# A change to a kernel

A Trainium2 kernel in raw Bass. Each change is traced through the code before it is run; then its result is given, and at the end why.

## The inputs

From the reference program:

~~~python
kernel_name = 'mk_adj_preln_d2_adj_r2_b61508'
_drawn_inputs = setup_inputs
def setup_inputs(seed: int=0):
    np.random.seed(seed)
    _w = jnp.asarray
    def _rec_inputs():
        import jax
        import jax.numpy as jnp
        _gk = jax.random.key(seed)
        x = -0.0003929 + 0.9999 * jax.random.normal(jax.random.fold_in(_gk, 1), (32, 256, 256), jnp.float32)
        _a = jax.random.bernoulli(jax.random.fold_in(_gk, 2), 0.0078125, (32, 256, 256))
        _a = jnp.logical_or(_a, jnp.eye(256, dtype=bool))
        _af = _a.astype(jnp.float32)
        _af = _af * jax.random.uniform(jax.random.fold_in(_gk, 3), (32, 256, 256), jnp.float32, 0.05, 1)
        adj = _af
        return (x, adj)
    x, adj = _rec_inputs()
    def _L0_gnn_setup():
        import jax, jax.numpy as jnp
        import numpy as np
        EPS = 1e-06
        key = jax.random.key(seed)
        k1, k2, k3 = jax.random.split(key, 3)
        B, N, F, O = (8, 2048, 256, 256)
        x = jax.random.normal(k1, (B, N, F), dtype=jnp.float32)
        adj = jax.random.uniform(k2, (B, N, N), dtype=jnp.float32)
        W = jax.random.normal(k3, (O, 2 * F), dtype=jnp.float32) * (1.0 / np.sqrt(2 * F))
        return {'x': x, 'adj': adj, 'W': W}
    _L0_gnn_all = _L0_gnn_setup()
    _L0_gnn_in = {k: v for k, v in _L0_gnn_all.items() if k in ('W',)}
    del _L0_gnn_all
    def _L1_gnn_setup():
        import jax, jax.numpy as jnp
        import numpy as np
        EMBED_DIM = 256
        NUM_HEADS = 8
        HEAD_DIM = EMBED_DIM // NUM_HEADS
        SCALE = HEAD_DIM ** (-0.5)
        B, S = (16, 512)
        key = jax.random.key(seed)
        ks = jax.random.split(key, 12)
        init = lambda k, shape: jax.random.normal(k, shape, dtype=jnp.float32) * EMBED_DIM ** (-0.5)
        return {'x': jax.random.normal(ks[0], (B, S, EMBED_DIM), dtype=jnp.float32), 'adj_matrix': jax.random.uniform(ks[1], (B, S, S), dtype=jnp.float32), 'bond_matrix': jax.random.uniform(ks[2], (B, S, S), dtype=jnp.float32), 'Wq': init(ks[3], (EMBED_DIM, EMBED_DIM)), 'bq': jnp.zeros((EMBED_DIM,), jnp.float32), 'Wk': init(ks[4], (EMBED_DIM, EMBED_DIM)), 'bk': jnp.zeros((EMBED_DIM,), jnp.float32), 'Wv': init(ks[5], (EMBED_DIM, EMBED_DIM)), 'bv': jnp.zeros((EMBED_DIM,), jnp.float32), 'Wo': init(ks[6], (EMBED_DIM, EMBED_DIM)), 'bo': jnp.zeros((EMBED_DIM,), jnp.float32), 'seq_len': S}
    _L1_gnn_all = _L1_gnn_setup()
    _L1_gnn_in = {k: v for k, v in _L1_gnn_all.items() if k in ('Wq', 'bq', 'Wk', 'bk', 'Wv', 'bv', 'Wo', 'bo')}
    del _L1_gnn_all
    return {'x': x, 'adj': adj, 'L0_gnn_W': _L0_gnn_in['W'], 'L1_gnn_Wq': _L1_gnn_in['Wq'], 'L1_gnn_bq': _L1_gnn_in['bq'], 'L1_gnn_Wk': _L1_gnn_in['Wk'], 'L1_gnn_bk': _L1_gnn_in['bk'], 'L1_gnn_Wv': _L1_gnn_in['Wv'], 'L1_gnn_bv': _L1_gnn_in['bv'], 'L1_gnn_Wo': _L1_gnn_in['Wo'], 'L1_gnn_bo': _L1_gnn_in['bo']}
def setup_inputs(seed=0):
    import zlib
    import numpy as np
    out = dict(_drawn_inputs(seed))
    spreads = {'L1_gnn_bq': (0.0, 0.8),
     'L1_gnn_bk': (0.0, 0.8),
     'L1_gnn_bv': (0.0, 0.1),
     'L1_gnn_bo': (0.0, 0.1)}
    factors = {'L1_gnn_Wq': 8.0, 'L1_gnn_Wk': 8.0}
    for name, (base, spread) in spreads.items():
        noise = np.random.default_rng([zlib.crc32(name.encode()), seed]).standard_normal(out[name].shape)
        drawn = base * np.exp(spread * noise) if base else spread * noise
        out[name] = jnp.asarray(drawn.astype(out[name].dtype))
    for name, factor in factors.items():
        out[name] = (out[name] * factor).astype(out[name].dtype)
    return out
~~~

## The kernel

This version passes the check below. Parts that the changes do not touch are left out, as marked.

~~~python
from contextlib import ExitStack
import concourse.bass as bass
from concourse import mybir
ALU = mybir.AluOpType
ACT = mybir.ActivationFunctionType
F32 = mybir.dt.float32
F32R = mybir.dt.float32r
P = 128
N = 256
F = 256
T = N // P
H = 8
D = F // H
G = P // D
LN_EPS = 1e-5
DEG_EPS = 1e-6
SCALE2 = 2.0 * float(D) ** -0.5
LOWEST = -3.0e38
PARTS = ((0, 0), (0, 1), (1, 0))
K_LO, K_HI, Q_HI, Q_LO = range(4)
STACK = ((K_HI, Q_HI), (K_LO, Q_HI), (K_HI, Q_LO))
STACK_ROWS = D * len(STACK)
STACK_INC = 16 * len(STACK)
AHEAD, BEHIND = 4, 3
FIRST_PAIR = 2
def shifted(i, by):
    return (i[0], i[1] + by)
def wait_count(eng, sem, i, per=1, more=0):
    j, c = i
    fixed = per * c + more
    if isinstance(j, int):
        if fixed > 0:
            eng.wait_ge(sem, fixed)
    else:
        assert 2 * per * FIRST_PAIR + fixed > 0
        eng.wait_ge(sem, j * (2 * per) + fixed)
def wait_dma(eng, sems, i, inc=16):
    j, c = i
    sem, fixed = sems[c % 2], inc * (c // 2 + 1)
    if isinstance(j, int):
        if fixed > 0:
            eng.wait_ge(sem, fixed)
    else:
        assert inc * FIRST_PAIR + fixed > 0
        eng.wait_ge(sem, j * inc + fixed)
def pass_waits(eng, s_passed):
    eng.sem_inc(s_passed, 1)
def batch_of(dram, i):
    return dram[i[0] * 2 + i[1]]
def build(nc, x, adjq, adjt, w0, wq, wk, wv, wo, bq, bk, bv, bo, out):
    B = x.shape[0]
    assert B % 2 == 0 and B >= 16 and N == 2 * P and F == 2 * P
    with ExitStack() as ctx:
        def sb(name, shape, dt=F32):
            return ctx.enter_context(nc.sbuf_tensor(name, shape, dt))
        def ps(name):
            return ctx.enter_context(nc.psum_tensor(name, [P, T, 256], F32))
        def sem(name):
            return ctx.enter_context(nc.semaphore(name))
        def sems(name):
            return [sem(f"{name}_of_parity{p}") for p in range(2)]
        w_raw = sb("w_raw", [P, 12, 256])
        w_hi, w_lo = sb("w_hi", [P, 12, 256], F32R), sb("w_lo", [P, 12, 256], F32R)
        W = (w_hi, w_lo)
        W0, WQ, WK, WV, WO = 0, 4, 6, 8, 10
        bq_sb, bk_sb, bv_sb = (sb(n, [P, T]) for n in ("bq_sb", "bk_sb", "bv_sb"))
        bv_wide = sb("bv_wide", [P, T, P])
# ... lines 68 to 73 left out
        adjt_sb = [sb(f"adjt_sb{p}", [P, T, N]) for p in range(2)]
# ... lines 75 to 78 left out
        var1, var2 = sb("var1", [P, T]), sb("var2", [P, T])
        rstd1, rstd2 = sb("rstd1", [P, T]), sb("rstd2", [P, T])
        y1, y2 = sb("y1", [P, T, F]), sb("y2", [P, T, F])
        at = (sb("at_hi", [P, T, N], F32R), sb("at_lo", [P, T, N], F32R))
        h1t = (sb("h1t_hi", [P, T, N], F32R), sb("h1t_lo", [P, T, N], F32R))
        nbr_in = (sb("nbr_in_hi", [P, T, F], F32R), sb("nbr_in_lo", [P, T, F], F32R))
        deg, deg_max, deg_inv = sb("deg", [P, T]), sb("deg_max", [P, T]), sb("deg_inv", [P, T])
        self_part = sb("self_part", [P, T, F])
        l0_sum = sb("l0_sum", [P, T, F])
        x1 = [sb(f"x1_{p}", [P, T, F]) for p in range(2)]
        x1_biased = [sb(f"x1_biased{p}", [P, T, F]) for p in range(2)]
        h2t = (sb("h2t_hi", [P, T, N], F32R), sb("h2t_lo", [P, T, N], F32R))
        kq = [sb(f"kq{p}", [P, 4, T, N], F32R) for p in range(2)]
        kq_stack = [sb(f"kq_stack{p}", [STACK_ROWS, G, 2, T, N], F32R) for p in range(2)]
        v_sb = [sb(f"v_sb{p}", [P, T, F]) for p in range(2)]
# ... lines 94 to 96 left out
        probs = [sb(f"probs{p}", [P, T, N]) for p in range(2)]
        attn = [sb(f"attn{p}", [P, T, N]) for p in range(2)]
        attn_t = sb("attn_t", [P, H, T, N])
        ctxt = (sb("ctxt_hi", [P, T, N], F32R), sb("ctxt_lo", [P, T, N], F32R))
        out_sb = [sb(f"out_sb{p}", [P, T, F]) for p in range(2)]
        ps_s = [ps("ps_s0"), ps("ps_s1")]
        ps_t = [ps("ps_t0"), ps("ps_t1")]
        ps_ctx = ps("ps_ctx")
        ps_front = [ps(f"ps_front{r}") for r in range(3)]
        s_weights_first, s_weights = sem("s_weights_first"), sem("s_weights")
        s_x, s_adjt, s_adjq, s_mask = sems("s_x"), sems("s_adjt"), sems("s_adjq"), sems("s_mask")
        s_stored = sems("s_stored")
# ... lines 109 to 112 left out
        s_w_hi, s_w_lo = sem("s_w_hi"), sem("s_w_lo")
# ... lines 114 to 123 left out
        s_ctx_hi, s_ctx_lo = sem("s_ctx_hi"), sem("s_ctx_lo")
        s_out, s_added = sem("s_out"), sem("s_added")
        s_stats1, s_mv1, s_var1 = sem("s_stats1"), sem("s_mv1"), sem("s_var1")
        s_rstd1, s_y1 = sem("s_rstd1"), sem("s_y1")
        s_at_hi, s_at_lo = sem("s_at_hi"), sem("s_at_lo")
        s_y1t, s_h1t_hi, s_h1t_lo = sem("s_y1t"), sem("s_h1t_hi"), sem("s_h1t_lo")
        s_nbr_in, s_nbr_in_hi, s_nbr_in_lo = sem("s_nbr_in"), sem("s_nbr_in_hi"), sem("s_nbr_in_lo")
        s_self, s_self_copied = sem("s_self"), sem("s_self_copied")
        s_nbr = sem("s_nbr")
        s_deg, s_deg_max, s_deg_inv = sem("s_deg"), sem("s_deg_max"), sem("s_deg_inv")
        s_l0_sum, s_x1 = sem("s_l0_sum"), sem("s_x1")
# ... lines 135 to 137 left out
        s_y2t, s_h2t_hi, s_h2t_lo = sem("s_y2t"), sem("s_h2t_hi"), sem("s_h2t_lo")
        s_q, s_q_hi, s_q_lo = sem("s_q"), sem("s_q_hi"), sem("s_q_lo")
        s_k, s_k_hi, s_k_lo = sem("s_k"), sem("s_k_hi"), sem("s_k_lo")
        s_v, s_v_copied = sem("s_v"), sem("s_v_copied")
        block = ctx.enter_context(nc.Block())
        def there(i, by=0):
            return not isinstance(i[0], int) or 0 <= i[1] + by < B
        def at_start(i, c):
            return isinstance(i[0], int) and i[1] == c
        def head_there(i, g):
            return there(i, g // H)
        def run(eng, iteration):
            last_pair = (B - 2 - AHEAD) // 2
            for c in range(-AHEAD, 2 * FIRST_PAIR):
                iteration((0, c))
            with eng.Fori(FIRST_PAIR, last_pair + 1) as j:
                iteration((j, 0))
                iteration((j, 1))
            for c in range(2 * last_pair + 2, B + BEHIND):
                iteration((0, c))
        @block.sync
        def _(sp):
            def load_weights():
                for dst, src in ((w_raw[:, W0:WQ, :], w0), (bv_sb[:, :], bv)):
                    sp.dma_start(dst, src).then_inc(s_weights_first, 16)
                for dst, src in ((w_raw[:, WO:WO + T, :], wo), (bo_row[:, :], bo), (w_raw[:, WQ:WQ + T, :], wq),
                                 (w_raw[:, WK:WK + T, :], wk), (w_raw[:, WV:WV + T, :], wv),
                                 (bq_sb[:, :], bq), (bk_sb[:, :], bk)):
                    sp.dma_start(dst, src).then_inc(s_weights, 16)
            def stack(m, g):
                for r, (k_part, q_part) in enumerate(STACK):
                    sp.dma_start(kq_stack[m[1] % 2][D * r:D * r + D, g, :, :, :].bitcast(F32),
                                 kq[m[1] % 2][D * g:D * g + D, k_part:q_part + 1:q_part - k_part, :, :].bitcast(F32))\
                      .then_inc(s_stack[g][m[1] % 2], 16)
            def iteration(i):
                if there(i, 3):
                    m = shifted(i, 3)
                    wait_count(sp, s_x1, m, 1, -1)
                    pass_waits(sp, s_passed)
                    sp.dma_start(x_sb[m[1] % 2][:, :, :], batch_of(x, m)).then_inc(s_x[m[1] % 2], 16)
                if there(i):
                    m = i
                    stack(m, 1)
                if there(i, 2):
                    m = shifted(i, 2)
                    wait_dma(sp, s_mask, shifted(m, -2))
                    pass_waits(sp, s_passed)
                    wait_count(sp, s_deg, m, 1, -1)
                    pass_waits(sp, s_passed)
                    sp.dma_start(adjq_sb[m[1] % 2][:, :, :], batch_of(adjq, m)).then_inc(s_adjq[m[1] % 2], 16)
                if there(i, -3):
                    m = shifted(i, -3)
                    wait_count(sp, s_added, m, 1, 1)
                    pass_waits(sp, s_passed)
                    sp.dma_start(batch_of(out, m), out_sb[m[1] % 2][:, :, :]).then_inc(s_stored[m[1] % 2], 16)
                if there(i, 3):
                    m = shifted(i, 3)
                    wait_count(sp, s_at_lo, m, 1, -1)
                    pass_waits(sp, s_passed)
                    sp.dma_start(adjt_sb[m[1] % 2][:, :, :], batch_of(adjt, m)).then_inc(s_adjt[m[1] % 2], 16)
                    if at_start(m, 0):
                        load_weights()
                if there(i):
                    m = i
                    stack(m, 2)
                if there(i, 1):
                    m = shifted(i, 1)
                    wait_dma(sp, s_adjq, m)
                    pass_waits(sp, s_passed)
                    wait_count(sp, s_masked, m, H, -H)
                    pass_waits(sp, s_passed)
                    sp.dma_start(mask[m[1] % 2][:, :, :], adjq_sb[m[1] % 2][:, :, :]).then_inc(s_mask[m[1] % 2], 16)
                if there(i):
                    m = i
                    stack(m, 3)
                if there(i, 1):
                    m = shifted(i, 1)
                    wait_count(sp, s_scores, m, H, -H)
                    pass_waits(sp, s_passed)
                    for s_part in (s_q_hi, s_q_lo, s_k_hi, s_k_lo):
                        wait_count(sp, s_part, m, 1, 1)
                        pass_waits(sp, s_passed)
                    stack(m, 0)
# ... lines 221 to 224 left out
        def _(pe):
            mm = nc.tensor.matmul
            def product(dst, stationary, moving, first_s=0, first_m=0):
                for o in range(T):
                    for c in range(T):
                        for n, (a, b) in enumerate(PARTS):
                            last = mm(dst[:, o, :], stationary[a][:, first_s + c, o * P:o * P + P],
                                      moving[b][:, first_m + c, :],
                                      start=(c == 0 and n == 0), stop=(c == T - 1 and n == len(PARTS) - 1))
                return last
            def transposed(dst, src):
                for f in range(T):
                    for t in range(T):
                        last = nc.tensor.transpose(dst[:, f, t * P:t * P + P], src[:, t, f * P:f * P + P], ident[:, :])
                return last
            def bank_read(eng, *readers):
                for s_reader, m in readers:
                    if there(m):
                        wait_count(eng, s_reader, m, 1, 1)
                        return
            def scores(i, g):
                p, ft, j = (i[1] + g // H) % 2, g % H // G, g % G
                wait_count(pe, s_masked, i, H, g - 1)
                if ft == 0:
                    wait_dma(pe, s_stack[j], shifted(i, g // H), STACK_INC)
                for t in range(T):
                    last = mm(ps_s[g % 2][:, t, :], kq_stack[p][:, j, 1, ft, t * P:t * P + P],
                              kq_stack[p][:, j, 0, ft, :],
                              start=True, stop=True)
                last.then_inc(s_scores, 1)
            def attn_transposed(i, g):
                wait_count(pe, s_attn, i, H, g + 1)
                wait_count(pe, s_attn_copied, i, H, g - 1)
                transposed(ps_t[g % 2], attn[g % 2]).then_inc(s_attn_t, 1)
            def context(i, ft):
                for c in range(T):
                    for j in range(G):
                        h = G * ft + j
                        last = mm(ps_ctx[D * j:D * j + D, ft, :], v_sb[i[1] % 2][:, c, D * h:D * h + D],
                                  attn_t[:, h, c, :], start=(c == 0), stop=(c == T - 1))
                return last
            def output_bias():
                pe.wait_ge(s_consts, 2)
                pe.wait_ge(s_weights, 16 * 7)
                pe.wait_ge(s_bv_wide, 1)
                for c in range(T):
                    mm(ps_ctx[:, 0, :], bv_wide[:, c, :], w_raw[:, WO + c, :], start=(c == 0), stop=False)
                mm(ps_ctx[:, 0, :], ones_row[:, :], bo_row[:, :], start=False, stop=True)\
                  .then_inc(s_bias_ready, 1)
            pe.wait_ge(s_ident, 2)
            def iteration(i):
                for g in range(H):
                    if head_there(i, g + 1):
                        scores(i, g + 1)
                    if g == 0 and there(i, -2):
                        m = shifted(i, -2)
                        wait_count(pe, s_ctx_lo, m, 1, 1)
                        bank_read(pe, (s_self_copied, shifted(m, 4)),
                                      (s_v_copied, shifted(m, 2)),
                                      (s_added, shifted(m, -1)))
                        product(ps_front[0], ctxt, W, first_m=WO).then_inc(s_out, 1)
                    if g == 1 and there(i, 3):
                        m = shifted(i, 3)
                        wait_count(pe, s_y1, m, 1, 1)
                        bank_read(pe, (s_k_lo, shifted(m, -2)),
                                      (s_h2t_lo, shifted(m, -2)),
                                      (s_h1t_lo, shifted(m, -1)))
                        transposed(ps_front[2], y1).then_inc(s_y1t, 1)
                    if g == 4 and there(i, -1):
                        m = shifted(i, -1)
                        wait_count(pe, s_attn_copied, m, H, H)
                        context(m, 1).then_inc(s_ctx, 1)
                    if g == 5 and there(i, 3):
                        m = shifted(i, 3)
                        if at_start(m, 0):
                            pe.wait_ge(s_w_lo, 1)
                        wait_count(pe, s_h1t_lo, m, 1, 1)
                        bank_read(pe, (s_v_copied, shifted(m, -2)),
                                      (s_added, shifted(m, -5)),
                                      (s_self_copied, shifted(m, -1)))
                        product(ps_front[0], h1t, W, first_m=W0).then_inc(s_self, 1)
                    if g == 7 and there(i, 2):
                        m = shifted(i, 2)
                        if at_start(m, 0):
                            pe.wait_ge(s_w_hi, 2)
                            pe.wait_ge(s_w_lo, 2)
                        wait_count(pe, s_h2t_lo, m, 1, 1)
                        bank_read(pe, (s_nbr_in_lo, shifted(m, 1)), (s_l0_sum, m), (s_q_lo, shifted(m, -1)))
                        product(ps_front[1], W, h2t, first_s=WQ).then_inc(s_q, 1)
                        wait_count(pe, s_h2t_lo, m, 1, 1)
                        bank_read(pe, (s_h2t_lo, m), (s_h1t_lo, shifted(m, 1)), (s_k_lo, shifted(m, -1)))
                        product(ps_front[2], W, h2t, first_s=WK).then_inc(s_k, 1)
                    if head_there(i, g - 3):
                        attn_transposed(i, g - 3)
                    if g == 0 and there(i, 2):
                        m = shifted(i, 2)
                        if at_start(m, 0):
                            output_bias()
                        wait_count(pe, s_nbr_in_lo, m, 1, 1)
                        wait_count(pe, s_at_hi, m, 1, 1)
                        wait_count(pe, s_at_lo, m, 1, 1)
                        bank_read(pe, (s_q_lo, shifted(m, -1)), (s_nbr_in_lo, m), (s_l0_sum, shifted(m, -1)))
                        product(ps_front[1], at, nbr_in).then_inc(s_nbr, 1)
                    if g == 1 and there(i, 1):
                        m = shifted(i, 1)
                        wait_count(pe, s_h2t_lo, m, 1, 1)
                        bank_read(pe, (s_added, shifted(m, -3)),
                                      (s_self_copied, shifted(m, 1)),
                                      (s_v_copied, shifted(m, -1)))
                        product(ps_front[0], h2t, W, first_m=WV).then_inc(s_v, 1)
                    if g == 2 and there(i, -1):
                        m = shifted(i, -1)
                        wait_count(pe, s_attn_copied, m, H, G)
                        wait_count(pe, s_v_copied, m, 1, 1)
                        wait_count(pe, s_ctx_lo, m, 1, 0)
                        if at_start(m, 0):
                            pe.wait_ge(s_bias_copied, 1)
                        context(m, 0).then_inc(s_ctx_half, 1)
                    if g == 4 and there(i, 3):
                        m = shifted(i, 3)
                        if at_start(m, 0):
                            pe.wait_ge(s_w_hi, 1)
                            pe.wait_ge(s_w_lo, 1)
                        wait_count(pe, s_h1t_lo, m, 1, 1)
                        bank_read(pe, (s_l0_sum, shifted(m, -1)),
                                      (s_q_lo, shifted(m, -2)),
                                      (s_nbr_in_lo, shifted(m, -1)))
                        product(ps_front[1], h1t, W, first_m=W0 + T).then_inc(s_nbr_in, 1)
                    if g == 4 and there(i, 2):
                        m = shifted(i, 2)
                        wait_count(pe, s_y2, m, 1, 1)
                        bank_read(pe, (s_h1t_lo, shifted(m, 1)),
                                      (s_k_lo, shifted(m, -1)),
                                      (s_h2t_lo, shifted(m, -1)))
                        transposed(ps_front[2], y2).then_inc(s_y2t, 1)
            run(pe, iteration)
        @block.scalar
        def _(act):
            copy = ACT.Copy
            act.wait_ge(s_weights_first, 16 * 2)
            nc.scalar.activation(w_hi[:, :WQ, :], w_raw[:, :WQ, :], copy).then_inc(s_w_hi, 1)
            def exponentials(i, g):
                p = g % 2
                wait_count(act, s_negmax, i, H, g + 1)
                wait_count(act, s_attn, i, H, g - 1)
                for t in range(T):
                    last = nc.scalar.activation(probs[p][:, t, :], masked[p][:, t, :], ACT.Exp,
                                                bias=neg_max[:, p, t:t + 1], scale=SCALE2,
                                                accum_out=row_sum[:, p, t:t + 1])
                last.then_inc(s_exp, 1)
            def attn_copy(i, g):
                wait_count(act, s_attn_t, i, H, g + 1)
                used = shifted(i, g // H)
                wait_count(act, s_ctx if g % H >= G else s_ctx_half, used, 1, 0)
                nc.scalar.activation(attn_t[:, g % H, :, :], ps_t[g % 2][:, :, :], copy)\
                  .then_inc(s_attn_copied, 1)
            def iteration(i):
                for g in range(H):
                    if head_there(i, g - 4):
                        attn_copy(i, g - 4)
                    if g == 4 and there(i, -1):
                        m = shifted(i, -1)
                        wait_count(act, s_ctx, m, 1, 1)
                        wait_count(act, s_out, m, 1, 0)
                        nc.scalar.activation(ctxt[0][:, :, :], ps_ctx[:, :, :], copy).then_inc(s_ctx_hi, 1)
                    if g == 4 and there(i, 1):
                        m = shifted(i, 1)
                        wait_count(act, s_v, m, 1, 1)
                        wait_count(act, s_ctx, m, 1, -1)
                        nc.scalar.activation(v_sb[m[1] % 2][:, :, :], ps_front[0][:, :, :], copy)\
                          .then_inc(s_v_copied, 1)
                    if g == 6 and there(i, 3):
                        m = shifted(i, 3)
                        wait_count(act, s_self, m, 1, 1)
                        wait_count(act, s_l0_sum, m, 1, 0)
                        nc.scalar.activation(self_part[:, :, :], ps_front[0][:, :, :], copy)\
                          .then_inc(s_self_copied, 1)
                    if g == 7 and there(i, 2):
                        m = shifted(i, 2)
                        wait_count(act, s_k, m, 1, 1)
                        for f in range(T):
                            last = nc.scalar.activation(kq[m[1] % 2][:, K_HI, f, :], ps_front[2][:, f, :],
                                                        ACT.Identity, bias=bk_sb[:, f:f + 1])
                        last.then_inc(s_k_hi, 1)
                    if head_there(i, g):
                        exponentials(i, g)
                    if g == 1 and there(i, 3):
                        m = shifted(i, 3)
                        wait_count(act, s_y1t, m, 1, 1)
                        wait_count(act, s_self, m, 1, 0)
                        nc.scalar.activation(h1t[0][:, :, :], ps_front[2][:, :, :], ACT.Relu)\
                          .then_inc(s_h1t_hi, 1)
                        if at_start(m, 0):
                            act.wait_ge(s_weights, 16 * 7)
                            nc.scalar.activation(w_hi[:, WQ:, :], w_raw[:, WQ:, :], copy).then_inc(s_w_hi, 1)
                    if g == 4 and there(i, 3):
                        m = shifted(i, 3)
                        wait_count(act, s_nbr_in, m, 1, 1)
                        wait_count(act, s_nbr, m, 1, 0)
                        nc.scalar.activation(nbr_in[0][:, :, :], ps_front[1][:, :, :], copy)\
                          .then_inc(s_nbr_in_hi, 1)
                    if g == 4 and there(i, 2):
                        m = shifted(i, 2)
                        wait_count(act, s_y2t, m, 1, 1)
                        wait_count(act, s_v, m, 1, 0)
                        nc.scalar.activation(h2t[0][:, :, :], ps_front[2][:, :, :], ACT.Relu)\
                          .then_inc(s_h2t_hi, 1)
                    if g == 6 and there(i, 2):
                        m = shifted(i, 2)
                        if at_start(m, 0):
                            act.wait_ge(s_bias_ready, 1)
                            nc.scalar.activation(out_bias[:, :], ps_ctx[:, 0, :], copy)\
                              .then_inc(s_bias_copied, 1)
                        wait_count(act, s_q, m, 1, 1)
                        for head in range(G):
                            wait_dma(act, s_stack[head], shifted(m, -2), STACK_INC)
# ... lines 441 to 446 left out
        def _(dve):
            v = nc.vector
            f32 = lambda ap: ap.bitcast(F32)
            def statistics(m, src, stats, mv, s_stats, s_mv):
                for t in range(T):
                    last = v.bn_stats(stats[:, t, :], src[:, t, :])
                last.then_inc(s_stats, 1)
                wait_count(dve, s_stats, m, 1, 1)
                pass_waits(dve, s_passed)
                for t in range(T):
                    last = v.bn_aggr(mv[:, t, :], stats[:, t, :])
                last.then_inc(s_mv, 1)
            def normalised(dst, src, mv, rstd):
                for t in range(T):
                    last = v.tensor_scalar(dst[:, t, :], src[:, t, :], mv[:, t, 0:1], rstd[:, t:t + 1],
                                           ALU.subtract, ALU.mult)
                return last
            def masked_scores(i, g):
                p, m = g % 2, (i[1] + g // H) % 2
                wait_count(dve, s_scores, i, H, g + 1)
                wait_count(dve, s_exp, i, H, g - 1)
                if g % H == 0:
                    wait_dma(dve, s_mask, shifted(i, g // H))
                pass_waits(dve, s_passed)
                for t in range(T):
                    last = v.tensor_tensor_reduce(out=masked[p][:, t, :], in0=ps_s[p][:, t, :], in1=mask[m][:, t, :],
                                                  scale=1.0, scalar=LOWEST, op0=ALU.mult, op1=ALU.max,
                                                  accum_out=row_max[:, p, t:t + 1])
                last.then_inc(s_masked, 1)
            def inverse_sums(i, g):
                p = g % 2
                wait_count(dve, s_exp, i, H, g + 1)
                wait_count(dve, s_attn, i, H, g - 1)
                v.reciprocal(inv_sum[:, p, :], row_sum[:, p, :]).then_inc(s_inv, 1)
            def iteration(i):
                for g in range(H):
# ... lines 483 to 513 left out
                    if g == 2 and there(i, 3):
                        m = shifted(i, 3)
                        if at_start(m, 0):
# ... lines 517 to 520 left out
                            v.tensor_tensor(w_lo[:, :WQ, :], w_raw[:, :WQ, :], f32(w_hi[:, :WQ, :]), ALU.subtract)\
                              .then_inc(s_w_lo, 1)
                        wait_count(dve, s_h1t_hi, m, 1, 1)
                        v.scalar_tensor_tensor(h1t[1][:, :, :], ps_front[2][:, :, :], 0.0, f32(h1t[0][:, :, :]),
                                               ALU.max, ALU.subtract).then_inc(s_h1t_lo, 1)
                    if g == 3 and there(i, 2):
                        m = shifted(i, 2)
                        wait_count(dve, s_rstd2, m, 1, 1)
                        wait_count(dve, s_y2t, m, 1, 0)
                        normalised(y2, x1[m[1] % 2], mv2, rstd2).then_inc(s_y2, 1)
                    if g == 4 and there(i, 4):
                        m = shifted(i, 4)
# ... lines 533 to 536 left out
                    if g == 5 and there(i, 3):
                        m = shifted(i, 3)
                        wait_count(dve, s_nbr_in_hi, m, 1, 1)
                        v.tensor_tensor(nbr_in[1][:, :, :], ps_front[1][:, :, :], f32(nbr_in[0][:, :, :]), ALU.subtract)\
                         .then_inc(s_nbr_in_lo, 1)
                        if at_start(m, 0):
                            dve.wait_ge(s_w_hi, 2)
                            v.tensor_tensor(w_lo[:, WQ:, :], w_raw[:, WQ:, :], f32(w_hi[:, WQ:, :]), ALU.subtract)\
                              .then_inc(s_w_lo, 1)
                    if g == 5 and there(i, 2):
                        m = shifted(i, 2)
                        wait_count(dve, s_h2t_hi, m, 1, 1)
                        v.scalar_tensor_tensor(h2t[1][:, :, :], ps_front[2][:, :, :], 0.0, f32(h2t[0][:, :, :]),
                                               ALU.max, ALU.subtract).then_inc(s_h2t_lo, 1)
                    if g == 5 and there(i, -1):
                        m = shifted(i, -1)
                        wait_count(dve, s_ctx_hi, m, 1, 1)
                        v.tensor_tensor(ctxt[1][:, :, :], ps_ctx[:, :, :], f32(ctxt[0][:, :, :]), ALU.subtract)\
                         .then_inc(s_ctx_lo, 1)
                    if g == 5 and there(i, 3):
                        m = shifted(i, 3)
# ... lines 558 to 589 left out
        def _(pool):
# ... lines 591 to 598 left out
            def negative_maxima(i, g):
                p = g % 2
                wait_count(pool, s_masked, i, H, g + 1)
                pass_waits(pool, s_passed)
                gp.tensor_scalar(neg_max[:, p, :], row_max[:, p, :], -SCALE2, 0.0, ALU.mult, ALU.add)\
                  .then_inc(s_negmax, 1)
            def normalised_attention(i, g):
                p = g % 2
                wait_count(pool, s_inv, i, H, g + 1)
                wait_count(pool, s_attn_t, i, H, g - 1)
                pass_waits(pool, s_passed)
                for t in range(T):
                    last = gp.tensor_scalar(attn[p][:, t, :], probs[p][:, t, :], inv_sum[:, p, t:t + 1], 0.0,
                                            ALU.mult, ALU.add)
                last.then_inc(s_attn, 1)
            def iteration(i):
                for g in range(H):
                    if g == 3 and there(i, 3):
                        m = shifted(i, 3)
                        wait_dma(pool, s_adjt, m)
                        wait_count(pool, s_nbr, m, 1, 0)
                        pass_waits(pool, s_passed)
                        gp.tensor_scalar(at[0][:, :, :], adjt_sb[m[1] % 2][:, :, :], 1.0, 0.0, ALU.mult, ALU.add)\
                          .then_inc(s_at_hi, 1)
                    if g == 4 and there(i, 2):
                        m = shifted(i, 2)
                        wait_count(pool, s_mv2, m, 1, 1)
                        wait_count(pool, s_y2, m, 1, 0)
                        pass_waits(pool, s_passed)
                        gp.tensor_scalar(var2[:, :], mv2[:, :, 1], LN_EPS, 0.0, ALU.add, ALU.add)\
                          .then_inc(s_var2, 1)
                        wait_count(pool, s_var2, m, 1, 1)
                        gp.tensor_tensor(rstd2[:, :], var2[:, :], minus_half[:, :], ALU.pow)\
                          .then_inc(s_rstd2, 1)
                    if g == 5 and there(i, 3):
                        m = shifted(i, 3)
                        wait_count(pool, s_at_hi, m, 1, 1)
                        gp.tensor_tensor(at[1][:, :, :], adjt_sb[m[1] % 2][:, :, :], at[0][:, :, :].bitcast(F32),
                                         ALU.subtract).then_inc(s_at_lo, 1)
                    if head_there(i, g - 2):
                        normalised_attention(i, g - 2)
                    if head_there(i, g):
                        negative_maxima(i, g)
                    if g == 1 and there(i):
                        m = i
                        wait_count(pool, s_x1, m, 1, 1)
                        wait_count(pool, s_added, m, 1, -1)
                        if at_start(m, 0):
                            pool.wait_ge(s_bias_copied, 1)
                        gp.tensor_tensor(x1_biased[m[1] % 2][:, :, :], x1[m[1] % 2][:, :, :],
                                         out_bias[:, :].unsqueeze(1).to_broadcast([P, T, F]), ALU.add)\
                                           .then_inc(s_x1_biased, 1)
                    if g == 6 and there(i, 4):
                        m = shifted(i, 4)
                        wait_count(pool, s_mv1, m, 1, 1)
                        wait_count(pool, s_y1, m, 1, 0)
                        pass_waits(pool, s_passed)
                        gp.tensor_scalar(var1[:, :], mv1[:, :, 1], LN_EPS, 0.0, ALU.add, ALU.add)\
                          .then_inc(s_var1, 1)
                        wait_count(pool, s_var1, m, 1, 1)
                        gp.tensor_tensor(rstd1[:, :], var1[:, :], minus_half[:, :], ALU.pow)\
                          .then_inc(s_rstd1, 1)
            run(pool, iteration)
def kernel(x, adj, L0_gnn_W, L1_gnn_Wq, L1_gnn_bq, L1_gnn_Wk, L1_gnn_bk, L1_gnn_Wv, L1_gnn_bv, L1_gnn_Wo, L1_gnn_bo):
# ... lines 663 to 666 left out
    B = x.shape[0]
    def weight(w):
        w = np.asarray(w)
        return np.ascontiguousarray(w.T.reshape(-1, P, w.shape[0]).transpose(1, 0, 2))
    def column(v):
        return np.ascontiguousarray(np.asarray(v).reshape(T, P).T)
# ... lines 673 to 688 left out
    ins = [nc.dram_tensor(name, v.shape, mybir.dt.from_np(v.dtype), kind="ExternalInput").ap()
           for name, v in arrays.items()]
    out = nc.dram_tensor("out", (B, P, T, F), F32, kind="ExternalOutput").ap()
# ... lines 692 to 695 left out
~~~

## The check

Each version is built for the chip and then run in the instruction-level simulator with its race detector on. The run must end, and the outputs must be finite and agree with the reference within bounds. A version can fail by a data race, a semaphore race, a deadlock, NaN or inf, wrong values, a read of memory that it has not written, or a refusal by the build. The simulator fills memory that was never written with NaN and refuses most reads of bytes that still belong to an earlier tile.

## Change 1, to the kernel above

~~~diff
--- before.py
+++ after.py
@@ -16,7 +16,7 @@
 DEG_EPS = 1e-6
 SCALE2 = 2.0 * float(D) ** -0.5
 LOWEST = -3.0e38
-PARTS = ((0, 0), (0, 1), (1, 0))
+HI, LO = 0, 1
 K_LO, K_HI, Q_HI, Q_LO = range(4)
 STACK = ((K_HI, Q_HI), (K_LO, Q_HI), (K_HI, Q_LO))
 STACK_ROWS = D * len(STACK)
@@ -60,8 +60,8 @@
         def sems(name):
             return [sem(f"{name}_of_parity{p}") for p in range(2)]
         w_raw = sb("w_raw", [P, 12, 256])
-        w_hi, w_lo = sb("w_hi", [P, 12, 256], F32R), sb("w_lo", [P, 12, 256], F32R)
-        W = (w_hi, w_lo)
+        W = sb("w_parts", [P, 2, 12, 256], F32R)
+        w_hi, w_lo = W[:, HI, :, :], W[:, LO, :, :]
         W0, WQ, WK, WV, WO = 0, 4, 6, 8, 10
         bq_sb, bk_sb, bv_sb = (sb(n, [P, T]) for n in ("bq_sb", "bk_sb", "bv_sb"))
         bv_wide = sb("bv_wide", [P, T, P])
@@ -79,15 +79,13 @@
         var1, var2 = sb("var1", [P, T]), sb("var2", [P, T])
         rstd1, rstd2 = sb("rstd1", [P, T]), sb("rstd2", [P, T])
         y1, y2 = sb("y1", [P, T, F]), sb("y2", [P, T, F])
-        at = (sb("at_hi", [P, T, N], F32R), sb("at_lo", [P, T, N], F32R))
-        h1t = (sb("h1t_hi", [P, T, N], F32R), sb("h1t_lo", [P, T, N], F32R))
-        nbr_in = (sb("nbr_in_hi", [P, T, F], F32R), sb("nbr_in_lo", [P, T, F], F32R))
+        at, h1t, nbr_in = (sb(n, [P, 2, T, 256], F32R) for n in ("at", "h1t", "nbr_in"))
         deg, deg_max, deg_inv = sb("deg", [P, T]), sb("deg_max", [P, T]), sb("deg_inv", [P, T])
         self_part = sb("self_part", [P, T, F])
         l0_sum = sb("l0_sum", [P, T, F])
         x1 = [sb(f"x1_{p}", [P, T, F]) for p in range(2)]
         x1_biased = [sb(f"x1_biased{p}", [P, T, F]) for p in range(2)]
-        h2t = (sb("h2t_hi", [P, T, N], F32R), sb("h2t_lo", [P, T, N], F32R))
+        h2t = sb("h2t", [P, 2, T, N], F32R)
         kq = [sb(f"kq{p}", [P, 4, T, N], F32R) for p in range(2)]
         kq_stack = [sb(f"kq_stack{p}", [STACK_ROWS, G, 2, T, N], F32R) for p in range(2)]
         v_sb = [sb(f"v_sb{p}", [P, T, F]) for p in range(2)]
@@ -97,12 +95,14 @@
         probs = [sb(f"probs{p}", [P, T, N]) for p in range(2)]
         attn = [sb(f"attn{p}", [P, T, N]) for p in range(2)]
         attn_t = sb("attn_t", [P, H, T, N])
-        ctxt = (sb("ctxt_hi", [P, T, N], F32R), sb("ctxt_lo", [P, T, N], F32R))
+        ctxt = sb("ctxt", [P, 2, T, N], F32R)
         out_sb = [sb(f"out_sb{p}", [P, T, F]) for p in range(2)]
         ps_s = [ps("ps_s0"), ps("ps_s1")]
         ps_t = [ps("ps_t0"), ps("ps_t1")]
         ps_ctx = ps("ps_ctx")
-        ps_front = [ps(f"ps_front{r}") for r in range(3)]
+        ps_front0 = ps("ps_front0")
+        ps_pair = ctx.enter_context(nc.psum_tensor("ps_pair", [P, 2, T, 256], F32))
+        ps_front = [ps_front0, ps_pair[:, 0, :, :], ps_pair[:, 1, :, :]]
         s_weights_first, s_weights = sem("s_weights_first"), sem("s_weights")
         s_x, s_adjt, s_adjq, s_mask = sems("s_x"), sems("s_adjt"), sems("s_adjq"), sems("s_mask")
         s_stored = sems("s_stored")
@@ -128,7 +128,7 @@
         s_at_hi, s_at_lo = sem("s_at_hi"), sem("s_at_lo")
         s_y1t, s_h1t_hi, s_h1t_lo = sem("s_y1t"), sem("s_h1t_hi"), sem("s_h1t_lo")
         s_nbr_in, s_nbr_in_hi, s_nbr_in_lo = sem("s_nbr_in"), sem("s_nbr_in_hi"), sem("s_nbr_in_lo")
-        s_self, s_self_copied = sem("s_self"), sem("s_self_copied")
+        s_self_copied = sem("s_self_copied")
         s_nbr = sem("s_nbr")
         s_deg, s_deg_max, s_deg_inv = sem("s_deg"), sem("s_deg_max"), sem("s_deg_inv")
         s_l0_sum, s_x1 = sem("s_l0_sum"), sem("s_x1")
@@ -226,11 +226,23 @@
             mm = nc.tensor.matmul
             def product(dst, stationary, moving, first_s=0, first_m=0):
                 for o in range(T):
+                    both = dst[:, o, :].unsqueeze(1).to_broadcast([P, 2, 256])
+                    column = slice(o * P, o * P + P)
+                    mm(dst[:, o, :], stationary[:, LO, first_s, column], moving[:, HI, first_m, :],
+                       start=True, stop=False)
                     for c in range(T):
-                        for n, (a, b) in enumerate(PARTS):
-                            last = mm(dst[:, o, :], stationary[a][:, first_s + c, o * P:o * P + P],
-                                      moving[b][:, first_m + c, :],
-                                      start=(c == 0 and n == 0), stop=(c == T - 1 and n == len(PARTS) - 1))
+                        mm(both, stationary[:, HI, first_s + c, column], moving[:, :, first_m + c, :],
+                           start=False, stop=False)
+                    last = mm(dst[:, o, :], stationary[:, LO, first_s + 1, column], moving[:, HI, first_m + 1, :],
+                              start=False, stop=True)
+                return last
+            def self_and_nbr_in():
+                for t in range(T):
+                    for c in range(T):
+                        for n, (a, b) in enumerate(((HI, HI), (HI, LO), (LO, HI))):
+                            last = mm(ps_pair[:, t, :, :], h1t[:, a, c, t * P:t * P + P],
+                                      W[:, b, W0 + c:W0 + c + T + 1:T, :],
+                                      start=(c == 0 and n == 0), stop=(c == T - 1 and n == 2))
                 return last
             def transposed(dst, src):
                 for f in range(T):
@@ -279,7 +291,7 @@
                     if g == 0 and there(i, -2):
                         m = shifted(i, -2)
                         wait_count(pe, s_ctx_lo, m, 1, 1)
-                        bank_read(pe, (s_self_copied, shifted(m, 4)),
+                        bank_read(pe, (s_h2t_lo, shifted(m, 3)),
                                       (s_v_copied, shifted(m, 2)),
                                       (s_added, shifted(m, -1)))
                         product(ps_front[0], ctxt, W, first_m=WO).then_inc(s_out, 1)
@@ -287,22 +299,13 @@
                         m = shifted(i, 3)
                         wait_count(pe, s_y1, m, 1, 1)
                         bank_read(pe, (s_k_lo, shifted(m, -2)),
-                                      (s_h2t_lo, shifted(m, -2)),
+                                      (s_self_copied, shifted(m, -1)),
                                       (s_h1t_lo, shifted(m, -1)))
                         transposed(ps_front[2], y1).then_inc(s_y1t, 1)
                     if g == 4 and there(i, -1):
                         m = shifted(i, -1)
                         wait_count(pe, s_attn_copied, m, H, H)
                         context(m, 1).then_inc(s_ctx, 1)
-                    if g == 5 and there(i, 3):
-                        m = shifted(i, 3)
-                        if at_start(m, 0):
-                            pe.wait_ge(s_w_lo, 1)
-                        wait_count(pe, s_h1t_lo, m, 1, 1)
-                        bank_read(pe, (s_v_copied, shifted(m, -2)),
-                                      (s_added, shifted(m, -5)),
-                                      (s_self_copied, shifted(m, -1)))
-                        product(ps_front[0], h1t, W, first_m=W0).then_inc(s_self, 1)
                     if g == 7 and there(i, 2):
                         m = shifted(i, 2)
                         if at_start(m, 0):
@@ -310,9 +313,10 @@
                             pe.wait_ge(s_w_lo, 2)
                         wait_count(pe, s_h2t_lo, m, 1, 1)
                         bank_read(pe, (s_nbr_in_lo, shifted(m, 1)), (s_l0_sum, m), (s_q_lo, shifted(m, -1)))
+                        bank_read(pe, (s_self_copied, shifted(m, 1)))
                         product(ps_front[1], W, h2t, first_s=WQ).then_inc(s_q, 1)
                         wait_count(pe, s_h2t_lo, m, 1, 1)
-                        bank_read(pe, (s_h2t_lo, m), (s_h1t_lo, shifted(m, 1)), (s_k_lo, shifted(m, -1)))
+                        bank_read(pe, (s_nbr_in_lo, shifted(m, 1)), (s_h1t_lo, m), (s_k_lo, shifted(m, -1)))
                         product(ps_front[2], W, h2t, first_s=WK).then_inc(s_k, 1)
                     if head_there(i, g - 3):
                         attn_transposed(i, g - 3)
@@ -324,12 +328,13 @@
                         wait_count(pe, s_at_hi, m, 1, 1)
                         wait_count(pe, s_at_lo, m, 1, 1)
                         bank_read(pe, (s_q_lo, shifted(m, -1)), (s_nbr_in_lo, m), (s_l0_sum, shifted(m, -1)))
+                        bank_read(pe, (s_self_copied, m))
                         product(ps_front[1], at, nbr_in).then_inc(s_nbr, 1)
                     if g == 1 and there(i, 1):
                         m = shifted(i, 1)
                         wait_count(pe, s_h2t_lo, m, 1, 1)
                         bank_read(pe, (s_added, shifted(m, -3)),
-                                      (s_self_copied, shifted(m, 1)),
+                                      (s_h2t_lo, m),
                                       (s_v_copied, shifted(m, -1)))
                         product(ps_front[0], h2t, W, first_m=WV).then_inc(s_v, 1)
                     if g == 2 and there(i, -1):
@@ -340,7 +345,7 @@
                         if at_start(m, 0):
                             pe.wait_ge(s_bias_copied, 1)
                         context(m, 0).then_inc(s_ctx_half, 1)
-                    if g == 4 and there(i, 3):
+                    if g == 3 and there(i, 3):
                         m = shifted(i, 3)
                         if at_start(m, 0):
                             pe.wait_ge(s_w_hi, 1)
@@ -349,14 +354,15 @@
                         bank_read(pe, (s_l0_sum, shifted(m, -1)),
                                       (s_q_lo, shifted(m, -2)),
                                       (s_nbr_in_lo, shifted(m, -1)))
-                        product(ps_front[1], h1t, W, first_m=W0 + T).then_inc(s_nbr_in, 1)
-                    if g == 4 and there(i, 2):
+                        bank_read(pe, (s_k_lo, shifted(m, -2)))
+                        self_and_nbr_in().then_inc(s_nbr_in, 1)
+                    if g == 5 and there(i, 2):
                         m = shifted(i, 2)
                         wait_count(pe, s_y2, m, 1, 1)
-                        bank_read(pe, (s_h1t_lo, shifted(m, 1)),
-                                      (s_k_lo, shifted(m, -1)),
+                        bank_read(pe, (s_v_copied, shifted(m, -1)),
+                                      (s_added, shifted(m, -4)),
                                       (s_h2t_lo, shifted(m, -1)))
-                        transposed(ps_front[2], y2).then_inc(s_y2t, 1)
+                        transposed(ps_front[0], y2).then_inc(s_y2t, 1)
             run(pe, iteration)
         @block.scalar
         def _(act):
@@ -386,18 +392,18 @@
                         m = shifted(i, -1)
                         wait_count(act, s_ctx, m, 1, 1)
                         wait_count(act, s_out, m, 1, 0)
-                        nc.scalar.activation(ctxt[0][:, :, :], ps_ctx[:, :, :], copy).then_inc(s_ctx_hi, 1)
+                        nc.scalar.activation(ctxt[:, HI, :, :], ps_ctx[:, :, :], copy).then_inc(s_ctx_hi, 1)
                     if g == 4 and there(i, 1):
                         m = shifted(i, 1)
                         wait_count(act, s_v, m, 1, 1)
                         wait_count(act, s_ctx, m, 1, -1)
                         nc.scalar.activation(v_sb[m[1] % 2][:, :, :], ps_front[0][:, :, :], copy)\
                           .then_inc(s_v_copied, 1)
-                    if g == 6 and there(i, 3):
-                        m = shifted(i, 3)
-                        wait_count(act, s_self, m, 1, 1)
+                    if g == 5 and there(i, 3):
+                        m = shifted(i, 3)
+                        wait_count(act, s_nbr_in, m, 1, 1)
                         wait_count(act, s_l0_sum, m, 1, 0)
-                        nc.scalar.activation(self_part[:, :, :], ps_front[0][:, :, :], copy)\
+                        nc.scalar.activation(self_part[:, :, :], ps_pair[:, :, 0, :], copy)\
                           .then_inc(s_self_copied, 1)
                     if g == 7 and there(i, 2):
                         m = shifted(i, 2)
@@ -411,8 +417,8 @@
                     if g == 1 and there(i, 3):
                         m = shifted(i, 3)
                         wait_count(act, s_y1t, m, 1, 1)
-                        wait_count(act, s_self, m, 1, 0)
-                        nc.scalar.activation(h1t[0][:, :, :], ps_front[2][:, :, :], ACT.Relu)\
+                        wait_count(act, s_nbr_in, m, 1, 0)
+                        nc.scalar.activation(h1t[:, HI, :, :], ps_front[2][:, :, :], ACT.Relu)\
                           .then_inc(s_h1t_hi, 1)
                         if at_start(m, 0):
                             act.wait_ge(s_weights, 16 * 7)
@@ -421,13 +427,13 @@
                         m = shifted(i, 3)
                         wait_count(act, s_nbr_in, m, 1, 1)
                         wait_count(act, s_nbr, m, 1, 0)
-                        nc.scalar.activation(nbr_in[0][:, :, :], ps_front[1][:, :, :], copy)\
+                        nc.scalar.activation(nbr_in[:, HI, :, :], ps_pair[:, :, 1, :], copy)\
                           .then_inc(s_nbr_in_hi, 1)
-                    if g == 4 and there(i, 2):
+                    if g == 5 and there(i, 2):
                         m = shifted(i, 2)
                         wait_count(act, s_y2t, m, 1, 1)
                         wait_count(act, s_v, m, 1, 0)
-                        nc.scalar.activation(h2t[0][:, :, :], ps_front[2][:, :, :], ACT.Relu)\
+                        nc.scalar.activation(h2t[:, HI, :, :], ps_front[0][:, :, :], ACT.Relu)\
                           .then_inc(s_h2t_hi, 1)
                     if g == 6 and there(i, 2):
                         m = shifted(i, 2)
@@ -521,7 +527,7 @@
                             v.tensor_tensor(w_lo[:, :WQ, :], w_raw[:, :WQ, :], f32(w_hi[:, :WQ, :]), ALU.subtract)\
                               .then_inc(s_w_lo, 1)
                         wait_count(dve, s_h1t_hi, m, 1, 1)
-                        v.scalar_tensor_tensor(h1t[1][:, :, :], ps_front[2][:, :, :], 0.0, f32(h1t[0][:, :, :]),
+                        v.scalar_tensor_tensor(h1t[:, LO, :, :], ps_front[2][:, :, :], 0.0, f32(h1t[:, HI, :, :]),
                                                ALU.max, ALU.subtract).then_inc(s_h1t_lo, 1)
                     if g == 3 and there(i, 2):
                         m = shifted(i, 2)
@@ -537,21 +543,21 @@
                     if g == 5 and there(i, 3):
                         m = shifted(i, 3)
                         wait_count(dve, s_nbr_in_hi, m, 1, 1)
-                        v.tensor_tensor(nbr_in[1][:, :, :], ps_front[1][:, :, :], f32(nbr_in[0][:, :, :]), ALU.subtract)\
+                        v.tensor_tensor(nbr_in[:, LO, :, :], ps_pair[:, :, 1, :], f32(nbr_in[:, HI, :, :]), ALU.subtract)\
                          .then_inc(s_nbr_in_lo, 1)
                         if at_start(m, 0):
                             dve.wait_ge(s_w_hi, 2)
                             v.tensor_tensor(w_lo[:, WQ:, :], w_raw[:, WQ:, :], f32(w_hi[:, WQ:, :]), ALU.subtract)\
                               .then_inc(s_w_lo, 1)
-                    if g == 5 and there(i, 2):
+                    if g == 6 and there(i, 2):
                         m = shifted(i, 2)
                         wait_count(dve, s_h2t_hi, m, 1, 1)
-                        v.scalar_tensor_tensor(h2t[1][:, :, :], ps_front[2][:, :, :], 0.0, f32(h2t[0][:, :, :]),
+                        v.scalar_tensor_tensor(h2t[:, LO, :, :], ps_front[0][:, :, :], 0.0, f32(h2t[:, HI, :, :]),
                                                ALU.max, ALU.subtract).then_inc(s_h2t_lo, 1)
                     if g == 5 and there(i, -1):
                         m = shifted(i, -1)
                         wait_count(dve, s_ctx_hi, m, 1, 1)
-                        v.tensor_tensor(ctxt[1][:, :, :], ps_ctx[:, :, :], f32(ctxt[0][:, :, :]), ALU.subtract)\
+                        v.tensor_tensor(ctxt[:, LO, :, :], ps_ctx[:, :, :], f32(ctxt[:, HI, :, :]), ALU.subtract)\
                          .then_inc(s_ctx_lo, 1)
                     if g == 5 and there(i, 3):
                         m = shifted(i, 3)
@@ -618,7 +624,7 @@
                         wait_dma(pool, s_adjt, m)
                         wait_count(pool, s_nbr, m, 1, 0)
                         pass_waits(pool, s_passed)
-                        gp.tensor_scalar(at[0][:, :, :], adjt_sb[m[1] % 2][:, :, :], 1.0, 0.0, ALU.mult, ALU.add)\
+                        gp.tensor_scalar(at[:, HI, :, :], adjt_sb[m[1] % 2][:, :, :], 1.0, 0.0, ALU.mult, ALU.add)\
                           .then_inc(s_at_hi, 1)
                     if g == 4 and there(i, 2):
                         m = shifted(i, 2)
@@ -633,7 +639,7 @@
                     if g == 5 and there(i, 3):
                         m = shifted(i, 3)
                         wait_count(pool, s_at_hi, m, 1, 1)
-                        gp.tensor_tensor(at[1][:, :, :], adjt_sb[m[1] % 2][:, :, :], at[0][:, :, :].bitcast(F32),
+                        gp.tensor_tensor(at[:, LO, :, :], adjt_sb[m[1] % 2][:, :, :], at[:, HI, :, :].bitcast(F32),
                                          ALU.subtract).then_inc(s_at_lo, 1)
                     if head_there(i, g - 2):
                         normalised_attention(i, g - 2)
~~~

### Trace

1. The diff, hunk by hunk.
 - `PARTS` goes; `HI, LO = 0, 1` arrives.
 - `W`, `at`, `h1t`, `nbr_in`, `h2t`, `ctxt` each become one F32R tensor with a part axis; `w_hi`, `w_lo` become views of `W`.
 - `ps_front[1]`, `ps_front[2]` become the halves of `ps_pair` [P, 2, T, 256].
 - `s_self` goes.
 - `product` is rewritten with a 512-column moving operand and a repeated output; `self_and_nbr_in` is new.
 - PE: self product at g 5 removed; combined product at g 3; y2 transpose moves to `ps_front[0]`, g 5; the `bank_read` lists change.
 - ACT: `self_part` from `ps_pair[:, :, 0, :]` at g 5; `nbr_in` from `ps_pair[:, :, 1, :]`; h2t at g 5.
 - DVE: h2t low at g 6 and `nbr_in` low from `ps_pair`. Pool: `at` renamed.

2. Space. `ps_pair` takes 2·2·256·4 = 4096 bytes per partition, two banks. With `ps_s` 2, `ps_t` 2, `ps_ctx` 1 and `ps_front0` 1 the total is 8 banks, as before. `ps_pair[:, 0]` is one whole bank and `ps_pair[:, 1]` the other. SBUF sizes do not change.

3. Does `product` compute the same sum? For each o: LO·HI at c 0, HI·(HI and LO) at c 0 and 1, LO·HI at c 1. These are the six old terms. The first matmul has `start=True`, so the bits of `dst[:, o, :]` are set; each column of `both` is then added to twice. The clear at o 1 strikes o 0 only after it is finished. The Trainium skill states add-where-set element by element; it does not say whether one matmul may name an output element twice. That remains a risk, not a finding. The 512 columns are at the moving limit.

4. Does `self_and_nbr_in` pick the right weights? `W0 + c:W0 + c + T + 1:T` gives 0, 2 for c 0 and 1, 3 for c 1: self and neighbour rows. Bank t receives self in columns 0–255 and neighbour in 256–511. Thus `ps_pair[:, :, 0, :]` is self for both t, and `[:, :, 1, :]` the neighbour half. Each such read touches both banks.

5. Rotation of `ps_front[0]`, in iteration i: out(i-2) at g 0, v(i+1) at g 1, y2t(i+2) at g 5. Out waits `s_h2t_lo` of i+1, the transpose of iteration i-1. V waits `s_added` of i-2, or at the start `s_h2t_lo` of i+1. The transpose waits `s_v_copied` of i+1. At i = B-1, out's first reader does not exist and `s_v_copied` of i stands in. First, middle and last trips close.

6. Rotation of the pair: nbr(i+2) at g 0 in bank 0, y1t(i+3) at g 1 in bank 1, the combined product at g 3 in both, then q and k at g 7.
 - The combined product waits `s_l0_sum` of i+2, `s_h1t_lo` of i+3 and `s_k_lo` of i+1.
 - q waits `s_nbr_in_lo` and `s_self_copied` of i+3; k follows on the same queue.

7. First trips: y1t(1) at i = -2 has no `s_k_lo` reader and waits only `(s_self_copied, shifted(m, -1))`. Could the neighbour half of m 0 still be read by DVE? No: at g 0 of i = -2 PE already passed `wait_count(pe, s_nbr_in_lo, m, 1, 1)` for nbr(0).

8. Last trip: at i = B-3, k(B-1) finds `s_nbr_in_lo` absent and takes `(s_h1t_lo, m)`, which does not cover the read of k(B-2). The line that closes it is earlier in g 7: `scores(i, 8)` is head 0 of batch B-2 and waits `s_stack[0]`, whose DMAs SP issued after `s_k_lo` reached B-1. Ordered.

9. SBUF reuse. The h1t high write waits `s_nbr_in` at m, so the previous combined product is complete. The h2t write waits `s_v` at m, and q, k of that batch precede v on PE. `self_part` waits `s_l0_sum` at m. Weights: PE waits `s_w_hi`, `s_w_lo` at 1 before the first combined product. Every renamed tensor has its HI writer on ACT or Pool and its LO writer on DVE or Pool.

10. Could the moves deadlock? PE g 3 needs DVE's h1t low at g 2 and l0_sum(i+2). The latter precedes DVE's y2 at g 3, since y2(i+2) depends on it. Then y2t at g 5 needs `s_v_copied` from ACT g 4; ACT h2t at g 5 and DVE at g 6 precede PE q at g 7, and ACT's q wait stands at g 6, after h2t. No printed cycle.

11. What orders the readers of the pair among themselves? ACT reads the neighbour columns at g 4 and increments `s_nbr_in_hi`. DVE at g 5 waits `wait_count(dve, s_nbr_in_hi, m, 1, 1)` and reads `ps_pair[:, :, 1, :]`. ACT at g 5 waits only `s_nbr_in` of m and `s_l0_sum` of m-1, then reads `ps_pair[:, :, 0, :]`. For m 0, i = -3: the waits are `s_nbr_in` 1 and `s_l0_sum` 0; attention heads do not exist yet, so ACT passes straight from the neighbour copy to `self_part`, at the moment when DVE is released. Both stream 512 elements from all 128 partitions of the same two banks.

12. Does an unrelated line separate them? In a middle trip ACT passes `attn_copy(i, 1)` first, which depends on `s_attn_t` from PE, not on `s_nbr_in_lo`. DVE's read does not wait on `s_self_copied`. The later waits on PE order only its writes behind both. So nothing printed orders the two reads.

13. Is a read against a read harmful at disjoint columns? The Trainium skill's PSUM page states that ScalarE and VectorE reading the same bank and quadrant at once raise a collision and mostly return wrong data, whether they share columns or not; reads against reads are named. Before the change self lived in `ps_front[0]` and the neighbour half in `ps_front[1]`, separate banks, so this overlap is new.

14. Remaining renames: `at` on Pool still waits `s_nbr` and `s_at_hi`; `ctxt` still waits `s_out` and `s_ctx_hi`. DVE's left-out lines are not needed for step 11.

15. Weighing: values, PE reuse and the queue order hold on the printed lines. The repeated matmul output is an unproved mechanism. The firmest fault is the unordered ACT and DVE reading of both pair banks, exposed from the first batch; whether the detector counts two reads as a bank conflict is the main doubt. The forecast is a PSUM bank conflict, with substantial room for a pass.

Verdict before the run: it fails with a data race (chance of passing: 48 in 100).

### Result

The version was refused by the build.

~~~text
AssertionError: Matmult output 0 (ps_pair): the access pattern [[1024, 128], [0, 2], [1, 256]] ([step, count] pairs, steps in elements) names some elements more than once. No semaphore wait can go between two writes of one instruction, and bass does not define which of them stays (an accumulating DMA loses additions). Name each element once, or split the instruction into several, each waiting for the one before to complete.
  line 366, in _: run(pe, iteration)
  line 152, in run: iteration((0, c))
  line 332, in iteration: product(ps_front[1], at, nbr_in).then_inc(s_nbr, 1)
  line 234, in product: mm(both, stationary[:, HI, first_s + c, column], moving[:, :, first_m + c, :],
~~~

## Trying a fix

Step 3 left this as a risk: `both` repeats `dst[:, o, :]` with step 0 and count 2, the `[0, 2]` in the message for `ps_pair`. The build refuses it. Each high and low moving part needs its own 256-column matmul. Step 11's unordered ACT and DVE reads also need ordering.

~~~diff
--- before.py
+++ after.py
@@ -227,11 +227,11 @@
             def product(dst, stationary, moving, first_s=0, first_m=0):
                 for o in range(T):
-                    both = dst[:, o, :].unsqueeze(1).to_broadcast([P, 2, 256])
                     column = slice(o * P, o * P + P)
                     mm(dst[:, o, :], stationary[:, LO, first_s, column], moving[:, HI, first_m, :],
                        start=True, stop=False)
                     for c in range(T):
-                        mm(both, stationary[:, HI, first_s + c, column], moving[:, :, first_m + c, :],
-                           start=False, stop=False)
+                        for part in (HI, LO):
+                            mm(dst[:, o, :], stationary[:, HI, first_s + c, column], moving[:, part, first_m + c, :],
+                               start=False, stop=False)
                     last = mm(dst[:, o, :], stationary[:, LO, first_s + 1, column], moving[:, HI, first_m + 1, :],
                               start=False, stop=True)
@@ -544,4 +544,5 @@
                         m = shifted(i, 3)
                         wait_count(dve, s_nbr_in_hi, m, 1, 1)
+                        wait_count(dve, s_self_copied, m, 1, 1)
                         v.tensor_tensor(nbr_in[:, LO, :, :], ps_pair[:, :, 1, :], f32(nbr_in[:, HI, :, :]), ALU.subtract)\
                          .then_inc(s_nbr_in_lo, 1)
~~~

Every output of `product` now names each element once, and its six terms per `o` stay. `self_and_nbr_in` already writes distinct columns. DVE now reads the pair after `self_part`, whose wait needs only `s_l0_sum` of the batch before, which DVE reached earlier. The new wait could close a cycle through `attn_copy(i, 1)`, yet that head likely needs only earlier DVE work. Left-out DVE lines and the moved bank rotation remain the doubt; a pass is likely. Chance of passing: 84 in 100.

The patched version passed the check.

The run confirms that the build accepts `product` with one 256-column part per matmul; no run tested the added DVE wait alone, and the patched version was not run on a chip. It gives up the 512-column operand in `product`, not in `self_and_nbr_in`, and the overlap of the two reads. "needs only `s_l0_sum` of the batch before" is false: `self_part` also waits `s_nbr_in` of m. What `attn_copy(i, 1)` needs was partly guessed from left-out DVE lines.

## Why change 1 failed

The rule that decides is the message's own: one instruction's output names each element once. It holds for accumulation too, since `start=False` on this matmul did not exempt it. Before the change, each matmul in the loop over `PARTS` wrote the 256 distinct columns of `dst[:, o, :]` once, and the parts were added by separate instructions.

On a chip. The build refuses this version, so no program exists and nothing reaches a chip.

The trace in hindsight. Step 3 reached the deciding line and left it: it computed that "each column of `both` is then added to twice" and called that "a risk, not a finding". Step 15 then ranked a possible conflict above a fact of the access pattern. Its claim that the values hold on the printed lines was false: they rested on the repeated output of step 3, for which bass does not define which write stays. The `unsqueeze(1).to_broadcast` on an output, against the distinct columns of `self_and_nbr_in`, was printed. The Trainium skill's page on DMA warns of a destination with a step of 0 and a count above 1; that concerns DMA only, but should have raised the rank.

Steps 11 to 13 describe a second fault: ACT reading `ps_pair[:, :, 0, :]` while DVE reads `ps_pair[:, :, 1, :]`. No run tested it alone, since the build stopped first; the printed waits support it, and the Trainium skill's PSUM page counts read against read. The patched version orders the two reads: DVE there also waits `wait_count(dve, s_self_copied, m, 1, 1)`.

To carry over. When an instruction's output pattern is changed, list its [step, count] pairs: this builder refuses a matmul output that names an element more than once, as a step of 0 with a count above 1 does, even where accumulation is intended.
